# A change to a kernel

A Trainium2 kernel in raw Bass. Each change is traced through the code before it is run; then its result is given, and at the end why.

## The inputs

From the reference program:

~~~python
kernel_name = 'mk_seq_postln_d2_jaxref_r4_0bd434'
~~~

The reference program's inputs, by name, type and shape:

~~~text
L0_attn_x: float32 [2, 2048, 256]
L0_attn_W_in: float32 [1024, 256]
L0_attn_W_conv: float32 [512, 1, 4]
L0_attn_W_xproj: float32 [48, 512]
L0_attn_W_dt: float32 [512, 16]
L0_attn_b_dt: float32 [512]
L0_attn_A_log: float32 [512, 16]
L0_attn_D: float32 [512]
L0_attn_W_out: float32 [256, 512]
L0_ffn_W_in: float32 [2040, 256]
L0_ffn_b_in: float32 [2040]
L0_ffn_W_out: float32 [256, 2040]
L1_attn_Wq: float32 [256, 1024]
L1_attn_Wk: float32 [256, 256]
L1_attn_Wv: float32 [256, 256]
L1_attn_Wo: float32 [1024, 256]
L1_ffn_gate_w: float32 [64, 256]
L1_ffn_w_gate: float32 [64, 192, 256]
L1_ffn_w_up: float32 [64, 192, 256]
L1_ffn_w_down: float32 [64, 256, 192]
~~~

## The kernel

This version passes the check below. Parts that the changes do not touch are left out, as marked.

~~~python
from contextlib import ExitStack
import itertools
import math
import concourse.bass as bass
from concourse import mybir
from concourse.alu_op_type import AluOpType as ALU
ACT = mybir.ActivationFunctionType
F32 = mybir.dt.float32
F32R = mybir.dt.float32r
BF16 = mybir.dt.bfloat16
P = 128
BATCH, LENGTH, DM = 2, 2048, 256
TOKENS = BATCH * LENGTH
# ... lines 14 to 16 left out
    def __init__(self, sem, per=1, ahead=0):
        self.sem, self.per, self.ahead = sem, per, ahead
    def credit(self, eng):
        eng.sem_inc(self.sem, self.ahead * self.per)
    def at(self, rnd, k=None):
        return (rnd + self.ahead) * self.per + (self.per if k is None else k)
class Front:
    def __init__(self, nc, room, shapes, signals, ahead=0):
        self.buf, self.sig, at = {}, {}, 0
# ... lines 26 to 30 left out
                "p (" + " ".join(letters) + ") -> p " + " ".join(letters), **dict(zip(letters, shape)))
            at += size
        for name, per in signals.items():
# ... lines 34 to 40 stand in the diff
    CHUNKS = TOKENS // TC
    PER_SEQ = LENGTH // TC
    NBC = RANK + 2 * NST
    LOW = 64
    PARTS = LOW + NBC
    HALVES = 2
# ... lines 47 to 55 stand in the diff
    SILU_X0_AT, SILU_Z1_AT, SILU_Z0_AT = 14, 16, 1
    SOFT_AT, DELTA_AT = (24, 28), (27, 31)
    U1_AT, U0_AT = 2, 29
    SHARED_AT = (0, 18, 20, 22)
    SKIP_AT = (13, 24)
    y_out_view = y_scr.rearrange("(d p) t -> p d t", p=P)
    xT_view = x_T.rearrange("(k p) t -> p k t", p=P)
    def use_of(kind, k, j=0):
        if kind == "z1":
            return FIRST_USES + USES * k + (DB if k + 1 < CHUNKS else 0) + j - DH
        place = {"x": 0, "xp": DB, "dt": DB + 1, "z0": 2 * DB + 1}[kind] + j
        if k == 0:
            return place
        return FIRST_USES + USES * (k - 1) + place + (DH if kind != "x" else 0)
    sems = []
    with ExitStack() as ctx:
        def sb(name, shape, dt=F32):
            return ctx.enter_context(nc.sbuf_tensor(name, shape, dt))
        def pb(name, shape):
            return ctx.enter_context(nc.psum_tensor(name, shape, F32))
        def tally(name, per=1, ahead=0):
            sems.append(nc.alloc_semaphore(name))
            return Tally(sems[-1], per, ahead)
        w_in = sb("w_in", [P, KD, 2 * DI])
        w_xp = sb("w_xp", [P, DB, PARTS])
        w_dt = sb("w_dt", [RANK, DI])
        taps = sb("taps", [P, DB, TAPS])
        dt_bias = sb("dt_bias", [P, DB])
# ... lines 84 to 90 stand in the diff
        xraw = sb("xraw", [P, DB, TC + TAPS - 1])
        tapped = sb("tapped", [P, 2, TAPS - 1, TC])
# ... lines 93 to 99 stand in the diff
        dBx = sb("dBx", [P, DRIVES, DH, TC])
        h = sb("h", [P, 2, DH, TC])
        hc = sb("hc", [P, 2, DH, TC])
# ... lines 103 to 118 stand in the diff
                return ps_y[:, 1, :]
            return ps_f[:, :]
# ... lines 121 to 123 left out
        sel_ready = tally("sel_ready")
# ... lines 125 to 128 left out
        front_ev = tally("front_ev")
# ... lines 130 to 133 left out
        xc_ready = tally("xc_ready", HALVES)
        sz_ready = tally("sz_ready", HALVES)
        sp_step = tally("sp_step", 3)
# ... lines 137 to 148 stand in the diff
        hc_shared = tally("hc_shared")
        c_taken = tally("c_taken")
# ... lines 151 to 157 stand in the diff
            return q // STEPS % PER_SEQ < PER_SEQ - 1
# ... lines 159 to 164 stand in the diff
        def _(sp_eng):
            def load(sem, *pairs):
                for dst, src in pairs:
                    with nc.allow_non_contiguous_dma(reason="small vectors, once"):
                        sp_eng.dma_start(dst, src).then_inc(sem, 16)
            load(front_ld.sem,
                 (w_in[:, :, :], W_inT.rearrange("(k p) n -> p k n", p=P)),
                 (taps[:, :, :], conv_w.rearrange("(d p) t -> p d t", p=P)))
            load(xt_ld[0].sem, (xt[:, 0, :, :], xT_view[:, :, 0:TC]))
            load(consts.sem,
                 (a_log[:, :, :], A_log.rearrange("(d p) n -> p d n", p=P)),
                 (w_xp[:, :, 0:NBC], W_xprojT.rearrange("(d p) n -> p d n", p=P)),
                 (w_xp[:, :, LOW:], W_xprojT.rearrange("(d p) n -> p d n", p=P)),
                 (w_dt[:, :], W_dtT),
# ... lines 179 to 187 stand in the diff
                    load(xt_ld[c % 2].sem, (xt[:, c % 2, :, :], xT_view[:, :, (c + 2) * TC:(c + 3) * TC]))
                for hv in range(HALVES):
# ... lines 190 to 195 stand in the diff
                    tree_first_loads(sp_eng, tree_front, y_scr, W_outT, ident)
            for hv in range(HALVES):
                sp_eng.wait_ge(y_out[hv].sem, y_out[hv].at(CHUNKS - 1))
        @block.tensor
        def _(pe):
            def freed(use):
                if use:
                    pe.wait_ge(front_ev.sem, use)
# ... lines 204 to 210 left out
            def x_proj(k, hv):
                if hv == 0 and k:
                    freed(use_of("xp", k))
                pe.wait_ge(xc_ready.sem, xc_ready.at(k, hv + 1))
                for d in range(hv * DH, (hv + 1) * DH):
                    last = nc.tensor.matmul(bank("xp", k)[0:PARTS, :], w_xp[:, d, :], xc[:, k % 2, d, :],
                                            start=d == 0, stop=d == DB - 1)
                if hv:
# ... lines 219 to 235 stand in the diff
                if n == 0 and q:
                    pe.wait_ge(ygated.sem, ygated.at(0, HALVES * c + hv))
                for i in range(DH):
                    last = nc.tensor.matmul(ps_y[:, i, :], idn[:, :], hc[:, q % 2, i, :], start=n == 0, stop=n == NST - 1)
                last.then_inc(reduce_done.sem, 1)
            def skip_input(q):
                c, hv, _ = parts_of(q)
                for i in range(DH):
                    d = hv * DH + i
                    nc.tensor.matmul(ps_y[:, i, :], skip[:, d, :], xc[:, c % 2, d, :], start=False, stop=False)
# ... lines 246 to 255 stand in the diff
                if k < CHUNKS:
                    if v in X_AT:
# ... lines 258 to 260 left out
                        in_proj(use_of("x", k, j), k, j)
                    elif v in XP_AT:
                        x_proj(k, XP_AT.index(v))
                    elif v in DT_AT:
# ... lines 265 to 270 left out
            for j in range(DB):
                in_proj(use_of("x", 0, j), 0, j, bank("x", 0, j))
            pe.wait_ge(zeroed.sem, 2)
            pe.wait_ge(consts.sem, 16 * CONSTS)
            for hv in range(HALVES):
                x_proj(0, hv)
            dt_proj(0, 0)
            for d in range(DB):
# ... lines 279 to 287 stand in the diff
            for q in range(UNITS):
                if not (q and shared(q - 1)):
# ... lines 290 to 294 left out
                if q + 1 < UNITS:
# ... lines 296 to 303 left out
        def _(act):
            def exp_tables():
                nc.scalar.preload_act_table_set("natural_log_exp_and_others")
            def evac_x(k, j):
                act.wait_ge(front_ps.sem, use_of("x", k, j) + 1)
                if k:
                    act.wait_ge(halo_done.sem, halo_done.at(k - 1))
# ... lines 311 to 317 stand in the diff
                nc.scalar.activation(delta[:, k % 2, d, :], bank("dt", k, d), ACT.Identity,
                                     bias=dt_bias[:, d:d + 1]).then_inc(front_ev.sem, 1)
            def evac_z(kind, k, j):
                act.wait_ge(front_ps.sem, use_of(kind, k, j) + 1)
                if k:
                    act.wait_ge(ygated.sem, ygated.at(k - 1, j // DH + 1))
                nc.scalar.activation(sz[:, j, :], ps_f[:, :], ACT.Copy).then_inc(front_ev.sem, 1)
            def tap(k, j, t):
                act.wait_ge(front_ev.sem, use_of("x", k, j) + 1)
                if j >= 2 and t == 1:
                    act.wait_ge(conv_step.sem, conv_step.at(k - 1, (j - 1) * (TAPS - 1)))
                nc.scalar.activation(tapped[:, j % 2, t - 1, :] if t else xc[:, k % 2, j, :], xraw[:, j, t:t + TC],
                                     ACT.Copy, scale=taps[:, j, t:t + 1]).then_inc(tap_done.sem, 1)
# ... lines 331 to 335 left out
            def silu_z(c, hv):
                blocks = slice(hv * DH, (hv + 1) * DH)
                act.wait_ge(front_ev.sem, use_of("z1" if hv else "z0", c, (hv + 1) * DH - 1) + 1)
                nc.scalar.activation(sz[:, blocks, :], sz[:, blocks, :], ACT.Silu).then_inc(sz_ready.sem, 1)
            def softplus(k, hv, part):
                rnd = HALVES * k + hv
                if part == 0:
                    act.wait_ge(front_ev.sem, use_of("dt", k, (hv + 1) * DH - 1) + 1)
                    if rnd:
                        act.wait_ge(delta_ready.sem, rnd)
                    ins = nc.scalar.activation(sp[:, :, :], delta[:, k % 2, hv * DH:(hv + 1) * DH, :], ACT.Abs)
                elif part == 1:
                    act.wait_ge(sp_step.sem, sp_step.at(rnd, 1))
                    ins = nc.scalar.activation(sp[:, :, :], sp[:, :, :], ACT.Exp, scale=-1.0)
                else:
# ... lines 351 to 372 stand in the diff
                    act.wait_ge(hc_shared.sem, shared_no[q] - 1)
                nc.scalar.activation(c_sb[:, 0, :], ps_c[:, 0, :], ACT.Copy).then_inc(c_taken.sem, 1)
            def carry(q):
                _, hv, n = parts_of(q)
                act.wait_ge(scan_done.sem, scan_done.at(q))
                nc.scalar.activation(h_in[:, n, hv * DH:(hv + 1) * DH], h[:, q % 2, :, TC - 1], ACT.Copy).then_inc(carry_done.sem, 1)
            act.wait_ge(zeroed.sem, 2)
            for j in range(DB):
                evac_x(0, j)
# ... lines 382 to 390 stand in the diff
            nc.scalar.activation(neg_a[:, :, :], a_log[:, :, :], ACT.Exp).then_inc(nega_step.sem, 1)
            act.wait_ge(nega_step.sem, 1)
            nc.scalar.activation(neg_a[:, :, :], neg_a[:, :, :], ACT.Copy, scale=-1.0).then_inc(nega_step.sem, 1)
            act.wait_ge(nega_step.sem, 2)
            evac_xp(0)
            for hv in range(HALVES):
                for d in range(hv * DH, (hv + 1) * DH):
# ... lines 398 to 415 stand in the diff
                    evac_z("z0", c, DH - 1)
                if v - 1 in Z1_AT:
                    evac_z("z1", c, DH + Z1_AT.index(v - 1))
                if k < CHUNKS:
                    if v - 1 in X_AT:
                        evac_x(k, X_AT.index(v - 1))
                    elif v - 1 in DT_AT:
                        evac_dt(k, DT_AT.index(v - 1))
                    elif v - 1 == Z0_AT[0]:
# ... lines 425 to 437 stand in the diff
                if v == SILU_Z1_AT:
                    if k < CHUNKS:
# ... lines 440 to 442 left out
                if k < CHUNKS:
# ... lines 444 to 450 left out
                    for half, at in enumerate(SOFT_AT):
                        if 0 <= v - at < 3:
                            softplus(k, half, v - at)
        @block.gpsimd
# ... lines 455 to 461 stand in the diff
                    pool.wait_ge(u_ready.sem, u_ready.at(c, hv + 1))
                nc.gpsimd.tensor_tensor(dBx[:, q % DRIVES, :, :], u[:, hv * DH:(hv + 1) * DH, :],
                                        b_all[:, n:n + 1, :].to_broadcast((P, DH, TC)), ALU.mult).then_inc(dbx_done.sem, 1)
            def weigh(q):
                pool.wait_ge(c_taken.sem, shared_no[q])
                pool.wait_ge(scan_done.sem, scan_done.at(q))
                if q >= 2:
                    pool.wait_ge(reduce_done.sem, reduce_done.at(q - 2))
                nc.gpsimd.tensor_tensor(hc[:, q % 2, :, :], h[:, q % 2, :, :], c_sb[:, :, :].to_broadcast((P, DH, TC)),
# ... lines 471 to 477 left out
            def add_tap(k, j, t):
# ... lines 479 to 481 left out
                nc.gpsimd.tensor_tensor(xc[:, k % 2, j, :], xc[:, k % 2, j, :], tapped[:, j % 2, t - 1, :],
                                        ALU.add).then_inc(conv_step.sem, 1)
# ... lines 484 to 493 left out
            pool.sem_inc(dbx_done.sem)
# ... lines 495 to 513 left out
        def _(dve):
            def first_taps():
                for j in range(DB):
                    for t in range(TAPS):
                        if t == 0:
                            dve.wait_ge(front_ev.sem, j + 1)
# ... lines 520 to 525 left out
            def low_parts(k):
                dve.wait_ge(high_done.sem, high_done.at(k))
                nc.vector.tensor_tensor(dbc[LOW:PARTS, k % 2, :], bank("xp", k)[LOW:PARTS, :], dbc[LOW:PARTS, k % 2, :].bitcast(F32),
                                        ALU.subtract).then_inc(front_ev.sem, 1)
            def make_delta(k, hv):
                blocks = slice(hv * DH, (hv + 1) * DH)
                dve.wait_ge(sp_step.sem, sp_step.at(HALVES * k + hv))
                nc.vector.scalar_tensor_tensor(delta[:, k % 2, blocks, :], delta[:, k % 2, blocks, :], 0.0, sp[:, :, :],
                                               ALU.max, ALU.add).then_inc(delta_ready.sem, 1)
            def scan(q):
                c, hv, n = parts_of(q)
                first = c % PER_SEQ == 0
                if not first:
                    dve.wait_ge(carry_done.sem, carry_no[q - STEPS])
                if q >= 2 and carries(q - 2):
                    dve.wait_ge(carry_done.sem, carry_no[q - 2])
                if q >= 2 and shared(q - 2):
                    dve.wait_ge(hc_shared.sem, shared_no[q - 2])
# ... lines 544 to 555 stand in the diff
                if q >= 2:
                    dve.wait_ge(reduce_done.sem, reduce_done.at(q - 2))
                nc.vector.tensor_tensor(hc[:, q % 2, :, :], h[:, q % 2, :, :], ps_c[:, :, :].to_broadcast((P, DH, TC)),
                                        ALU.mult).then_inc(hc_done.sem, 1)
            def gate_out(c, hv):
                dve.wait_ge(reduce_done.sem, STEPS * c + NST * (hv + 1))
# ... lines 562 to 565 left out
                                        ALU.mult).then_inc(ygated.sem, 1)
            nc.vector.memset(xraw[:, :, 0:TAPS - 1], 0.0).then_inc(zeroed.sem, 1)
            nc.vector.memset(w_xp[:, :, NBC:LOW], 0.0).then_inc(zeroed.sem, 1)
# ... lines 569 to 581 stand in the diff
            for q in range(UNITS):
                c, hv, n = parts_of(q)
# ... lines 584 to 589 left out
                if k < CHUNKS:
# ... lines 591 to 603 left out
def tree_first_loads(sp, front, y_scr, W_outT, ident):
    done = front.sig["tree_front"]
    sp.dma_start(front.buf["yt"][:, 0, :, :], y_scr.rearrange("(d p) t -> p d t", p=P)[:, :, 0:512]).then_inc(done.sem, 16)
    sp.dma_start(front.buf["w_out"], W_outT.rearrange("(d p) n -> p d n", p=P)).then_inc(done.sem, 16)
    sp.dma_start(front.buf["idn"], ident).then_inc(done.sem, 16)
def tree_ffn(nc, y_scr, x_rows, F_in, F_bias, F_out, up_paths, up_rights, x2_rows, x2_T, front, qkv_front, Wqk, Wv):
    DI, PAR = 512, 8
    DB = DI // P
    TILES = 4
    TC = TILES * P
    GROUPS = TOKENS // TC
    STEPS = PAR
# ... lines 616 to 633 left out
    with ExitStack() as ctx:
        def sb(name, shape, dt=F32):
            return ctx.enter_context(nc.sbuf_tensor(name, shape, dt))
        def pb(name, shape):
            return ctx.enter_context(nc.psum_tensor(name, shape, F32))
        def tally(name, per=1, ahead=0):
            sems.append(nc.alloc_semaphore(name))
            return Tally(sems[-1], per, ahead)
# ... lines 642 to 666 left out
        ps_c = pb("ps_c2", [P, 2, TC])
# ... lines 668 to 708 left out
        def _(sp):
# ... lines 710 to 719 left out
            def store_x2T(g, half):
                sp.wait_ge(tr_ev.sem, TURN["x2", g, 2 * half + 1] + 1)
                cols = slice(g * TC + half * 2 * P, g * TC + (half + 1) * 2 * P)
                sp.dma_start(x2T_view[:, :, cols], x2T[:, g % 2, :, half * 2 * P:(half + 1) * 2 * P]).then_inc(x2T_out[g % 2].sem, 16)
# ... lines 724 to 729 left out
            for half in range(2):
                some = slice(half * PAR // 2, (half + 1) * PAR // 2)
                for k in range(KD):
                    sp.dma_start(f_in[:, k, some, :, :], f_in_view[:, k, some, :, :]).then_inc(f_in_ld[half].sem, 16)
# ... lines 734 to 756 left out
        def _(pe):
# ... lines 758 to 795 left out
            def counts(n):
# ... lines 797 to 799 left out
                for part in range(2):
                    nc.tensor.matmul(ps_c[:, part, :], up_b[:, part, :], dec[:, n % 2, :], start=True, stop=True).then_inc(cnt_ps.sem, 1)
            def nodes_out(g, j, half):
                pe.wait_ge(masked.sem, masked.at(STEPS * g + (half + 1) * PAR // 2 - 1))
# ... lines 804 to 818 left out
            for p in range(-1, GROUPS):
                for a in range(STEPS):
                    j, half = divmod(a, 2)
# ... lines 822 to 840 left out
        def _(act):
            def take_x1(g, j):
# ... lines 843 to 845 left out
                nc.scalar.activation(x1T[:, g % 2, :, j * P:(j + 1) * P], ps_t[:, :, :], ACT.Copy).then_inc(tr_ev.sem, 1)
            def take_x2(g, j):
# ... lines 848 to 850 left out
                nc.scalar.activation(x2T[:, g % 2, :, j * P:(j + 1) * P], ps_t[:, :, :], ACT.Copy).then_inc(tr_ev.sem, 1)
            def gate(g, a):
                n = STEPS * g + a
                for part in range(2):
# ... lines 855 to 857 left out
                    nc.scalar.activation(acts[:, n % 2, part, :], ps_l[:, part, :], ACT.Silu,
                                         bias=f_bias[:, a, part:part + 1]).then_inc(silu_done.sem, 1)
            act.wait_ge(consts.sem, 16 * NCONST)
            nc.scalar.activation(up_b[:, :, :], up_f[:, :, :], ACT.Copy).then_inc(up_ready.sem, 1)
            for j in range(TILES):
                take_x1(0, j)
            for p in range(-1, GROUPS):
                for a in range(STEPS):
                    j, half = divmod(a, 2)
# ... lines 867 to 876 left out
        def _(pool):
            def inv_std(g, j, aggr, add, pw, mv, rstd, slots):
                n = tile_no(g, j) % slots
                pool.wait_ge(aggr.sem, aggr.at(g, j + 1))
                nc.gpsimd.tensor_tensor(rstd[:, n, :], mv[:, n, 1:2], eps_sb[:, :], ALU.add).then_inc(add.sem, 1)
                pool.wait_ge(add.sem, add.at(g, j + 1))
                nc.gpsimd.tensor_tensor(rstd[:, n, :], rstd[:, n, :], nhalf[:, :], ALU.pow).then_inc(pw.sem, 1)
            def first(g, j):
# ... lines 885 to 901 left out
        def _(dve):
# ... lines 903 to 906 left out
            def norm1_sums(g, j):
# ... lines 908 to 911 left out
                nc.vector.tensor_tensor(r1[:, j, :], rows_bank(g, j), xin[:, g % 2, j, :],
                                        ALU.add).then_inc(sum1.sem, 1)
# ... lines 914 to 922 left out
            def norm2_sums(g, j):
# ... lines 924 to 928 left out
                nc.vector.tensor_tensor(r2[:, n % 2, :], ps_d[:, j % 2, 0:DM], x1[:, g % 3, j, :], ALU.add).then_inc(sum2.sem, 1)
# ... lines 930 to 960 left out
            for p in range(-1, GROUPS):
                for a in range(STEPS):
                    j, half = divmod(a, 2)
# ... lines 964 to 982 left out
HEADS, KV, HD = 16, 4, 64
# ... lines 984 to 994 left out
def qkv(nc, x2_T, rope_t, q_scr, k_scr, v_scr, front, attn_front):
    TC = 512
    CHUNKS = TOKENS // TC
    PAIRS = KV + 1
    PER = TC // P
# ... lines 1000 to 1004 left out
    with ExitStack() as ctx:
        def sb(name, shape, dt=F32):
            return ctx.enter_context(nc.sbuf_tensor(name, shape, dt))
        def pb(name, shape):
            return ctx.enter_context(nc.psum_tensor(name, shape, F32))
        def tally(name, per=1, ahead=0):
            sems.append(nc.alloc_semaphore(name))
            return Tally(sems[-1], per, ahead)
# ... lines 1013 to 1032 left out
        def _(sp):
# ... lines 1034 to 1039 left out
            with sp.Fori(0, CHUNKS // 2) as i:
# ... lines 1041 to 1043 left out
                first = [sp.snap((2 * i + s) * PER) for s in range(2)]
# ... lines 1045 to 1127 left out
def load_keys(sp, front, k_scr, first):
    for half in range(2):
        for eo in range(2):
            rows = slice(half * HD + eo * (HD // 2), half * HD + (eo + 1) * (HD // 2))
# ... lines 1132 to 1136 left out
def load_queries(sp, front, q_scr, first, j):
    for half in range(2):
        for eo in range(2):
            rows = slice(half * HD + eo * (HD // 2), half * HD + (eo + 1) * (HD // 2))
# ... lines 1141 to 1148 left out
def attention(nc, q_scr, k_scr, v_scr, r_scr, ident, causal, attn_T, xs, front, route_front, Wo):
    BAND = 4
    QT = LENGTH // P
    BANDS = QT // BAND
    CW = 512
    CB = CW // P
    UNITS = [(BANDS - 1 - k, k) for k in range(BANDS // 2)]
    NU = len(UNITS)
    CHUNKS = [[(s, j, c) for s in unit for j in range(BAND) for c in range(s + 1)] for unit in UNITS]
    GROUPS = [[(s, kb) for s in unit for kb in range(CB * (s + 1))] for unit in UNITS]
    STEPS = len(CHUNKS[0])
    assert all(len(u) == STEPS for u in CHUNKS + GROUPS)
    PER = NU * STEPS
    TAKE = [CB * (long + 1) + 1 for long, short in UNITS]
    BLOCKS = sum(BAND * s + j + 1 for s in UNITS[0] for j in range(BAND))
    RING = 5
    SLOTS = 4
# ... lines 1166 to 1187 left out
    with ExitStack() as ctx:
        def sb(name, shape, dt=F32):
            return ctx.enter_context(nc.sbuf_tensor(name, shape, dt))
        def pb(name, shape):
            return ctx.enter_context(nc.psum_tensor(name, shape, F32))
        def tally(name, per=1, ahead=0):
            sems.append(nc.alloc_semaphore(name))
            return Tally(sems[-1], per, ahead)
# ... lines 1196 to 1260 left out
        def _(sp):
# ... lines 1262 to 1267 left out
            with sp.Fori(0, NGROUPS) as g:
# ... lines 1269 to 1284 left out
                with sp.Fori(0, GROUP) as j4:
# ... lines 1286 to 1288 left out
                    first = [sp.snap((hx // HEADS) * LENGTH + CW * s) for s in range(BANDS)]
# ... lines 1290 to 1472 left out
        def _(act):
            def exps(hx, k, v):
# ... lines 1475 to 1484 left out
                nc.scalar.activation(probs[:, k, at:at + n, :], ps_s[:, u % RING, 0:n * P], ACT.Exp, bias=negm[:, tile, :],
                                     scale=-1.0,
# ... lines 1487 to 1594 left out
MAXG = TOKENS * TOPK // P + EXPERTS + SPARE
# ... lines 1596 to 1623 left out
def route(nc, attn_T, x2_rows, gate_wT, before, iota_e, v_first, base, e_base, iota_g, incl, limit, shift, full, lin, spare, lane,
# ... lines 1625 to 1627 left out
    STEPS = 9
    SLOTS = 4
    sems = front.sems()
    w_o, idn, front_ld = front.buf["w_o"], front.buf["idn"], front.sig["front_ld3c"]
    with ExitStack() as ctx:
        def sb(name, shape, dt=F32):
            return ctx.enter_context(nc.sbuf_tensor(name, shape, dt))
        def pb(name, shape):
            return ctx.enter_context(nc.psum_tensor(name, shape, F32))
        def tally(name, per=1, ahead=0):
            sems.append(nc.alloc_semaphore(name))
            return Tally(sems[-1], per, ahead)
# ... lines 1640 to 1643 left out
        at = sb("at", [P, SLOTS, AB, P])
# ... lines 1645 to 1693 left out
        first = sb("first", [P, MAXG])
# ... lines 1695 to 1706 left out
        square, part = (small[:, 192 + 16 * n:194 + 16 * n].rearrange("p (h o) -> p h o", o=1) for n in range(2))
# ... lines 1708 to 1744 left out
        def _(sp):
            def load(t):
                rows, slot = slice(t * P, (t + 1) * P), t % SLOTS
# ... lines 1748 to 1914 left out
        def _(dve):
# ... lines 1916 to 2065 left out
            nc.vector.tensor_tensor(away[:, :], away[:, :], region[:, :], ALU.add).then_inc(plan_step.sem, 1)
# ... lines 2067 to 2069 left out
            nc.vector.tensor_tensor(first[:, :], first[:, :], away[:, :], ALU.add).then_inc(plan_step.sem, 1)
            plan_after(26)
            nc.vector.tensor_tensor(rows_sb[:, 0, :], fits[:, :], row[:, :], ALU.mult).then_inc(plan_step.sem, 1)
            nc.vector.tensor_scalar(plan_sb[:, MAXG:2 * MAXG], first[0:1, :], float(XROWS - P), None, ALU.min).then_inc(plan_step.sem, 1)
# ... lines 2074 to 2091 left out
def experts(nc, xs, plan_sb, rounds_sb, idn, weights_front, rows_front, W_guT, W_downT, y8, x3_rows, rows_in):
# ... lines 2093 to 2100 left out
    with ExitStack() as ctx:
        def sb(name, shape, dt=F32):
            return ctx.enter_context(nc.sbuf_tensor(name, shape, dt))
        def pb(name, shape):
            return ctx.enter_context(nc.psum_tensor(name, shape, F32))
        def tally(name, per=1, ahead=0):
            sems.append(nc.alloc_semaphore(name))
            return Tally(sems[-1], per, ahead)
# ... lines 2109 to 2212 left out
        def _(act):
# ... lines 2214 to 2218 left out
            def take_x(g, b):
                act.wait_ge(tx.sem, tx.at(g))
                nc.scalar.activation(xT[:, b, :, :], ps_x[:, b, 0:KD, :], ACT.Copy).then_inc(xT_ev.sem, 1)
# ... lines 2222 to 2224 left out
            def take_h(g, b):
                act.wait_ge(th.sem, th.at(g))
                nc.scalar.activation(hT[:, b, :, :], ps_h[0:H2, b, 0:2, :], ACT.Copy).then_inc(hT_ev.sem, 1)
# ... lines 2228 to 2275 left out
        def _(dve):
            def direct(g, s, loads):
                dve.wait_ge(x_ld[s].sem, 16 * loads)
                dve.wait_ge(y_freed.sem, y_freed.at(g - R))
                nc.vector.scalar_tensor_tensor(place[:, s, :], xr[:, s, DM:DM + 1], rows_sb[:, 0, bass.ds(g, 1)],
                                               rows_sb[:, 1, bass.ds(g, 1)], ALU.mult, ALU.add).then_inc(placed.sem, 1)
# ... lines 2282 to 2284 left out
            def scale(g, s):
# ... lines 2286 to 2300 left out
def combine(nc, y8, x3_rows, out, rows_in, idn):
    SLOTS = SUM_SLOTS
# ... lines 2303 to 2307 left out
    with ExitStack() as ctx:
        def sb(name, shape, dt=F32):
            return ctx.enter_context(nc.sbuf_tensor(name, shape, dt))
        def tally(name, per=1, ahead=0):
            sems.append(nc.alloc_semaphore(name))
            return Tally(sems[-1], per, ahead)
# ... lines 2314 to 2322 left out
        part = sb("part6", [P, 2, 1])
# ... lines 2324 to 2341 left out
        def _(sp):
            for t in range(SLOTS, NT):
                s, rows = t % SLOTS, slice(t * P, (t + 1) * P)
                sp.wait_ge(low_done.sem, low_done.at(t - SLOTS))
                sp.wait_ge(high_ps.sem, high_ps.at(t - SLOTS))
                sp.dma_start(parts[:, s, 0:TOPK, :], y_view[rows, :, :]).then_inc(in_ld[s].sem, 16)
                sp.dma_start(parts[:, s, TOPK, :], x3_rows[rows, :]).then_inc(in_ld[s].sem, 16)
# ... lines 2349 to 2359 left out
        def _(act):
            def inv_std(t):
                h = t % 2
                act.wait_ge(aggr.sem, aggr.at(t))
                nc.scalar.activation(log[:, h, :], mv[:, h, 1:2], ACT.Ln, bias=eps_sb[:, :]).then_inc(log_done.sem, 1)
# ... lines 2365 to 2367 left out
                nc.scalar.activation(guess[:, h, :], log[:, h, :], ACT.Exp, scale=-0.5).then_inc(guessed.sem, 1)
# ... lines 2369 to 2384 left out
        def _(dve):
# ... lines 2386 to 2390 left out
            def add_mid(t):
                h = t % 2
                dve.wait_ge(low_done.sem, low_done.at(t))
                nc.vector.tensor_tensor(mid[:, h, :], low[:, h, 0, :], low[:, h, 1, :], ALU.add).then_inc(mid_done.sem, 1)
            def add_high(t):
# ... lines 2396 to 2398 left out
                nc.vector.tensor_tensor(r4[:, t % 3, :], ps_r[:, h, 0:DM], mid[:, h, :], ALU.add).then_inc(summed.sem, 1)
# ... lines 2400 to 2406 left out
            def norm_square(t):
                h = t % 2
                dve.wait_ge(guessed.sem, guessed.at(t))
                nc.vector.tensor_scalar(square[:, h, :], mv[:, h, 1:2], EPS, guess[:, h, :], ALU.add, ALU.mult).then_inc(newton.sem, 1)
# ... lines 2411 to 2450 left out
    nc.all_engine_barrier()
def layers(nc, x_T, x_rows, W_inT, conv_w, W_xprojT, W_dtT, b_dt, A_log, D_skip, W_outT, F_in, F_bias, F_out, Wqk, Wv,
           Wo, gate_wT, W_guT, W_downT, sel_bc, ident, rope_t, causal, before, iota_e, v_first, base, e_base,
# ... lines 2454 to 2459 stand in the diff
    q_scr = scratch("q_scr", (BATCH * 2 * HEADS, HD // 2, LENGTH))
    k_scr = scratch("k_scr", (BATCH * 2 * KV, HD // 2, LENGTH))
    v_scr = scratch("v_scr", (TOKENS, KV * HD))
    r_scr = scratch("r_scr", (2, P, 8))
    attn_T = scratch("attn_T", (HEADS * HD, TOKENS))
    x3_rows = scratch("x3_rows", (TOKENS, DM))
    xs = scratch("xs", (XROWS, ROW))
    y8 = scratch("y8", (VMAX + 8 * P, DM))
# ... lines 2468 to 2474 stand in the diff
        attn_front = attention_front_of(nc, room_a)
        qkv(nc, x2_T, rope_t, q_scr, k_scr, v_scr, qkv_front, attn_front)
        route_front = route_front_of(nc, room_b)
        attention(nc, q_scr, k_scr, v_scr, r_scr, ident, causal, attn_T, xs, attn_front, route_front, Wo)
# ... lines 2479 to 2488 left out
def constants():
# ... lines 2490 to 2492 left out
    RANK, NST = 16, 16
    n = np.arange(2 * NST)
    sel = np.zeros((64 + RANK + 2 * NST, 2 * NST, P), f)
# ... lines 2496 to 2504 left out
        part, row = divmod(node + 1, P)
        row = row if part else row - 1
        up_rights[row, part] = 0
        at = node
# ... lines 2509 to 2522 left out
    return dict(
        sel_bc=sel, ident=np.eye(P, dtype=f), rope_t=rope,
# ... lines 2525 to 2529 left out
def kernel(**inputs):
# ... lines 2531 to 2541 left out
    given = dict(
        x_T=x.T, x_rows=x, W_inT=a("L0_attn_W_in").T, conv_w=a("L0_attn_W_conv").reshape(512, 4),
        W_xprojT=a("L0_attn_W_xproj").T, W_dtT=a("L0_attn_W_dt").T, b_dt=a("L0_attn_b_dt"), A_log=a("L0_attn_A_log"),
        D_skip=a("L0_attn_D"), W_outT=a("L0_attn_W_out").T, F_in=nodes(a("L0_ffn_W_in")).transpose(3, 0, 1, 2),
# ... lines 2546 to 2559 left out
~~~

## The check

Each version is built for the chip and then run in the instruction-level simulator with its race detector on. The run must end, and the outputs must be finite and agree with the reference within bounds. A version can fail by a data race, a semaphore race, a deadlock, NaN or inf, wrong values, a read of memory that it has not written, or a refusal by the build. The simulator fills memory that was never written with NaN and refuses most reads of bytes that still belong to an earlier tile.

## Change 1, to the kernel above

~~~diff
--- before.py
+++ after.py
@@ -34,7 +34,7 @@
             self.sig[name] = Tally(nc.alloc_semaphore(name), per, ahead)
     def sems(self):
         return [t.sem for t in self.sig.values()]
-def mamba(nc, x_T, W_inT, conv_w, W_xprojT, W_dtT, b_dt, A_log, D_skip, sel_bc, ident, y_scr, tree_front, W_outT):
+def mamba(nc, x_T, W_inT, conv_w, W_xprojT, W_dtT, b_dt, A_log, D_skip, sel_bc, ident, b_scr, y_scr, tree_front, W_outT):
     DI, NST, RANK, TAPS = 512, 16, 16, 4
     DB = DI // P
     TC = 512
@@ -47,9 +47,10 @@
     DH = DB // HALVES
     STEPS = HALVES * NST
     UNITS = CHUNKS * STEPS
-    RING, DRIVES = 3, 3
+    PAIRS, DRIVES = 2, 3
+    PIECES = 4
+    PER_PIECE = NST // PIECES
     FIRST_USES, USES = 2 * DB + 1 + DH, 3 * DB + 1
-    B_AHEAD = 4
     X_AT, Z1_AT, XP_AT, LOW_AT, DT_AT, Z0_AT = (1, 3, 5, 7), (9, 11), (16, 18), 20, (21, 23, 25, 27), (29, 31)
     TAP_AT = tuple(3 * j + 3 + h for j in range(DB) for h in range(2))
     ADD_AT = tuple(3 * j + a for j in range(DB) for a in (5, 6, 6))
@@ -84,7 +85,7 @@
         a_log = sb("a_log", [P, DB, NST])
         neg_a = sb("neg_a", [P, DB, NST])
         d_skip = sb("d_skip", [P, DB])
-        sel = sb("sel", [PARTS, 2 * NST, P], F32R)
+        sel = sb("sel", [PARTS, NST, P], F32R)
         idn = sb("idn1", [P, P])
         skip = sb("skip", [P, DB, P])
         xt = sb("xt", [P, 2, KD, TC])
@@ -93,7 +94,7 @@
         xc = sb("xc", [P, 2, DB, TC])
         sz = sb("sz", [P, DB, TC])
         dbc = sb("dbc", [PARTS, 2, TC], F32R)
-        dt_in = sb("dt_in", [RANK, TC])
+        dt_b = sb("dt_b", [RANK + NST, TC])
         sp = sb("sp", [P, DH, TC])
         delta = sb("delta", [P, 2, DB, TC])
         u = sb("u", [P, DB, TC])
@@ -103,16 +104,16 @@
         b_all = sb("b_all", [P, NST, TC])
         yg = sb("yg", [P, HALVES, DH, TC])
         h_in = sb("h_in", [P, NST, DB])
+        first_a = sb("first_a", [P, HALVES, NST])
         c_sb = sb("c_sb", [P, 1, TC])
-        sel_in = b_all[0:PARTS, :, :].rearrange("p n t -> p (n t)")[:, 0:2 * NST * P].rearrange("p (n q) -> p n q", q=P)
+        sel_in = b_all[0:PARTS, :, :].rearrange("p n t -> p (n t)")[:, 0:NST * P].rearrange("p (n q) -> p n q", q=P)
         ps_y = pb("ps_y", [P, DH, TC])
-        ps_a = pb("ps_a", [P, RING, TC])
-        ps_b = pb("ps_b", [P, TC])
+        ps_a = pb("ps_a", [P, PAIRS, DH, TC])
         ps_c = pb("ps_c", [P, 1, TC])
         ps_f = pb("ps_f", [P, TC])
         def bank(kind, k, j=0):
             if k == 0 and kind == "x" and j:
-                return ps_a[:, j - 1, :]
+                return ps_a[:, (j - 1) // DH, (j - 1) % DH, :]
             if k == 0 and kind == "xp":
                 return ps_y[:, 0, :]
             if k == 0 and kind == "dt" and j % 2 == 0:
@@ -137,12 +138,16 @@
         delta_ready = tally("delta_ready", HALVES)
         u_ready = tally("u_ready", HALVES)
         first_drive = tally("first_drive")
-        b_ready = tally("b_ready", NST)
-        b_taken = tally("b_taken", NST)
+        dt_taken = tally("dt_taken")
+        b_out = tally("b_out", 16)
+        b_ld = [tally("b_ld%d" % i, 16) for i in range(PIECES)]
+        cleared = tally("cleared")
+        first_a_done = tally("first_a_done")
+        entered = tally("entered")
         c_ready = tally("c_ready")
         dA_ready = tally("dA_ready", DH)
         dbx_done = tally("dbx_done")
-        scan_done = tally("scan_done", DH)
+        scan_done = tally("scan_done")
         carry_done = tally("carry_done")
         pool_seen = tally("pool_seen1")
         hc_done = tally("hc_done")
@@ -151,7 +156,7 @@
         reduce_done = tally("reduce_done")
         ygated = tally("ygated", HALVES)
         y_out = [tally("y_out0", 16), tally("y_out1", 16)]
-        CONSTS = 9
+        CONSTS = 8
         def parts_of(q):
             return q // STEPS, q // NST % HALVES, q % NST
         def carries(q):
@@ -159,6 +164,7 @@
         def shared(q):
             return q % STEPS in SHARED_AT
         shared_no = list(itertools.accumulate([int(shared(q)) for q in range(UNITS)]))
+        enter_no = list(itertools.accumulate([int(q // STEPS % PER_SEQ > 0) for q in range(UNITS)], initial=0))
         carry_no = list(itertools.accumulate([int(carries(q)) for q in range(UNITS)]))
         block = ctx.enter_context(nc.Block())
         @block.sync
@@ -179,9 +185,23 @@
                  (dt_bias[:, :], b_dt.rearrange("(d p) -> p d", p=P)),
                  (d_skip[:, :], D_skip.rearrange("(d p) -> p d", p=P)),
                  (idn[:, :], ident),
-                 (sel_in[:, 0:NST, :], sel_bc[:, 0:NST, :]),
-                 (sel_in[:, NST:, :], sel_bc[:, NST:, :]))
+                 (sel_in[:, :, :], sel_bc[:, NST:, :]))
             load(xt_ld[1].sem, (xt[:, 1, :, :], xT_view[:, :, TC:2 * TC]))
+            def store_b(k):
+                sp_eng.wait_ge(dt_taken.sem, dt_taken.at(k))
+                sp_eng.dma_start(b_scr[k % 2], dt_b[RANK:, :]).then_inc(b_out.sem, 16)
+                sp_eng.wait_ge(b_out.sem, b_out.at(k))
+            def spread_b(k, i):
+                if k:
+                    sp_eng.wait_ge(dbx_done.sem, dbx_done.at((k - 1) * STEPS + NST + PER_PIECE * (i + 1) - 1))
+                rows = slice(PER_PIECE * i, PER_PIECE * (i + 1))
+                sp_eng.dma_start(b_all[:, rows, :].rearrange("p n t -> p (n t)"),
+                                 b_scr[k % 2:k % 2 + 1, rows, :].rearrange("o n t -> o (n t)").to_broadcast((P, PER_PIECE * TC))
+                                 ).then_inc(b_ld[i].sem, 16)
+            store_b(0)
+            sp_eng.wait_ge(sel_ready.sem, 1)
+            for i in range(PIECES):
+                spread_b(0, i)
             for c in range(CHUNKS):
                 if c + 2 < CHUNKS:
                     sp_eng.wait_ge(front_ps.sem, use_of("z1", c, DB - 1) + 1)
@@ -190,6 +210,10 @@
                     sp_eng.wait_ge(ygated.sem, ygated.at(c, hv + 1))
                     sp_eng.dma_start(y_out_view[:, hv * DH:(hv + 1) * DH, c * TC:(c + 1) * TC],
                                      yg[:, hv, :, :]).then_inc(y_out[hv].sem, 16)
+                    if hv == 0 and c + 1 < CHUNKS:
+                        store_b(c + 1)
+                        for i in range(PIECES):
+                            spread_b(c + 1, i)
                 if c == CHUNKS // 2:
                     for hv in range(HALVES):
                         sp_eng.wait_ge(y_out[hv].sem, y_out[hv].at(0))
@@ -219,17 +243,11 @@
                     last.then_inc(front_ps.sem, 1)
             def dt_proj(k, d):
                 freed(use_of("dt", k, d) - int(k == 0 and d > 0))
-                nc.tensor.matmul(bank("dt", k, d), w_dt[:, d * P:(d + 1) * P], dt_in[:, :],
+                nc.tensor.matmul(bank("dt", k, d), w_dt[:, d * P:(d + 1) * P], dt_b[0:RANK, :],
                                  start=True, stop=True).then_inc(front_ps.sem, 1)
-            def spread_b(c, n):
-                if n == 0:
-                    pe.wait_ge(front_ev.sem, use_of("xp", c) + 1)
-                if c or n:
-                    pe.wait_ge(b_taken.sem, b_taken.at(c, n))
-                nc.tensor.matmul(ps_b[:, :], sel[:, n, :], dbc[:, c % 2, :], start=True, stop=True).then_inc(b_ready.sem, 1)
             def spread_c(q):
                 c, _, n = parts_of(q)
-                nc.tensor.matmul(ps_c[:, 0, :], sel[:, NST + n, :], dbc[:, c % 2, :],
+                nc.tensor.matmul(ps_c[:, 0, :], sel[:, n, :], dbc[:, c % 2, :],
                                  start=True, stop=True).then_inc(c_ready.sem, 1)
             def sum_states(q):
                 c, hv, n = parts_of(q)
@@ -246,10 +264,6 @@
             def front(q):
                 c, hv, n = parts_of(q)
                 k, v = c + 1, q % STEPS
-                if hv == 0 and n + B_AHEAD < NST:
-                    spread_b(c, n + B_AHEAD)
-                elif hv and k < CHUNKS and n + B_AHEAD >= NST:
-                    spread_b(k, n + B_AHEAD - NST)
                 if v in Z1_AT:
                     j = DH + Z1_AT.index(v)
                     in_proj(use_of("z1", c, j), c, DB + j)
@@ -279,9 +293,9 @@
                 if d + 1 < DB:
                     dt_proj(0, d + 1)
                 if d == 0:
-                    pe.wait_ge(sel_ready.sem, 2)
+                    pe.wait_ge(sel_ready.sem, 1)
+                    pe.wait_ge(front_ev.sem, use_of("xp", 0) + 1)
                     spread_c(0)
-                spread_b(0, d)
             for j in range(DH):
                 in_proj(use_of("z0", 0, j), 0, DB + j)
             pe.wait_ge(skip_ready.sem, DB)
@@ -311,7 +325,9 @@
                 nc.scalar.activation(xraw[:, j, TAPS - 1:], bank("x", k, j), ACT.Copy).then_inc(front_ev.sem, 1)
             def evac_xp(k):
                 act.wait_ge(front_ps.sem, use_of("xp", k) + 1)
-                nc.scalar.activation(dt_in[:, :], bank("xp", k)[0:RANK, :], ACT.Copy)
+                if k:
+                    act.wait_ge(b_out.sem, b_out.at(k - 1))
+                nc.scalar.activation(dt_b[:, :], bank("xp", k)[0:RANK + NST, :], ACT.Copy).then_inc(dt_taken.sem, 1)
                 nc.scalar.activation(dbc[:, k % 2, :], bank("xp", k)[0:PARTS, :], ACT.Copy).then_inc(high_done.sem, 1)
             def evac_dt(k, d):
                 act.wait_ge(front_ps.sem, use_of("dt", k, d) + 1)
@@ -351,22 +367,33 @@
                     act.wait_ge(sp_step.sem, sp_step.at(rnd, 2))
                     ins = nc.scalar.activation(sp[:, :, :], sp[:, :, :], ACT.Ln, bias=1.0)
                 ins.then_inc(sp_step.sem, 1)
-            def take_b(c, n):
-                act.wait_ge(b_ready.sem, b_ready.at(c, n + 1))
-                if c:
-                    act.wait_ge(dbx_done.sem, STEPS * (c - 1) + NST + n + 1)
-                nc.scalar.activation(b_all[:, n, :], ps_b[:, :], ACT.Copy).then_inc(b_taken.sem, 1)
-            def decay(s):
-                if s >= UNITS * DH:
+            def decay(q, i):
+                if q >= UNITS:
                     return
-                c, hv, n = parts_of(s // DH)
-                d = hv * DH + s % DH
-                if n == 0 and s % DH == 0:
+                c, hv, n = parts_of(q)
+                d = hv * DH + i
+                if n == 0 and i == 0:
                     act.wait_ge(delta_ready.sem, delta_ready.at(c, hv + 1))
-                if s >= RING:
-                    act.wait_ge(scan_done.sem, s - RING + 1)
-                nc.scalar.activation(ps_a[:, s % RING, :], delta[:, c % 2, d, :], ACT.Exp,
+                if q >= PAIRS:
+                    act.wait_ge(scan_done.sem, scan_done.at(q - PAIRS))
+                nc.scalar.activation(ps_a[:, q % PAIRS, i, min(i, 1):], delta[:, c % 2, d, min(i, 1):], ACT.Exp,
                                      scale=neg_a[:, d, n:n + 1]).then_inc(dA_ready.sem, 1)
+            def first_decays(c, hv):
+                d = hv * DH + 1
+                nc.scalar.activation(first_a[:, hv, :], neg_a[:, d, :], ACT.Exp,
+                                     scale=delta[:, c % 2, d, 0:1]).then_inc(first_a_done.sem, 1)
+            def enter(q):
+                if q >= UNITS or q // STEPS % PER_SEQ == 0:
+                    return
+                c, hv, n = parts_of(q)
+                if n == 0:
+                    first_decays(c, hv)
+                    act.wait_ge(first_a_done.sem, enter_no[q] // NST + 1)
+                act.wait_ge(carry_done.sem, carry_no[q - STEPS])
+                act.wait_ge(dbx_done.sem, dbx_done.at(q))
+                cell = dBx[:, q % DRIVES, 1, 0:1]
+                nc.scalar.activation(cell, h_in[:, n, hv * DH + 1:hv * DH + 2], ACT.Identity, bias=cell,
+                                     scale=first_a[:, hv, n:n + 1]).then_inc(entered.sem, 1)
             def take_c(q):
                 act.wait_ge(c_ready.sem, c_ready.at(q))
                 if shared_no[q] > 1:
@@ -382,9 +409,7 @@
             act.wait_ge(tap_done.sem, DH * TAPS)
             silu_x(0, 0)
             act.wait_ge(consts.sem, 16 * CONSTS)
-            for part in range(2):
-                half = slice(part * NST, (part + 1) * NST)
-                nc.scalar.activation(sel[:, half, :], sel_in[:, half, :], ACT.Copy).then_inc(sel_ready.sem, 1)
+            nc.scalar.activation(sel[:, :, :], sel_in[:, :, :], ACT.Copy).then_inc(sel_ready.sem, 1)
             act.wait_ge(tap_done.sem, DB * TAPS)
             silu_x(0, 1)
             exp_tables()
@@ -398,18 +423,16 @@
                     evac_dt(0, d)
                 for part in range(3):
                     softplus(0, hv, part)
-                for n in range(hv * DH, (hv + 1) * DH):
-                    take_b(0, n)
                 if hv == 0:
-                    for s in range(RING):
-                        decay(s)
+                    for i in range(DH):
+                        decay(0, i)
             for d in range(DB):
                 nc.scalar.activation(skip[:, d, :], idn[:, :], ACT.Copy, scale=d_skip[:, d:d + 1]).then_inc(skip_ready.sem, 1)
             evac_z("z0", 0, 0)
             for q in range(UNITS):
                 c, hv, n = parts_of(q)
                 k, v = c + 1, q % STEPS
-                decay(DH * q + RING)
+                decay(q + 1, 0)
                 if shared(q):
                     take_c(q)
                 if v == 0:
@@ -425,13 +448,10 @@
                         evac_z("z0", k, 0)
                     if v - 1 == XP_AT[1]:
                         evac_xp(k)
-                decay(DH * q + RING + 1)
+                decay(q + 1, 1)
+                enter(q + 1)
                 if carries(q):
                     carry(q)
-                if hv == 0 and n + B_AHEAD < NST:
-                    take_b(c, n + B_AHEAD)
-                elif hv and k < CHUNKS and n + B_AHEAD >= NST:
-                    take_b(k, n + B_AHEAD - NST)
                 if v == SILU_Z0_AT:
                     silu_z(c, 0)
                     exp_tables()
@@ -455,7 +475,7 @@
         def _(pool):
             def drive(q):
                 c, hv, n = parts_of(q)
-                pool.wait_ge(b_taken.sem, b_taken.at(c, n + 1))
+                pool.wait_ge(b_ld[n // PER_PIECE].sem, b_ld[n // PER_PIECE].at(c))
                 if q >= DRIVES:
                     pool.wait_ge(scan_done.sem, scan_done.at(q - DRIVES))
                 if n == 0:
@@ -544,12 +564,14 @@
                 elif q >= 2 and shared(q - 1):
                     dve.wait_ge(hc_done.sem, q - 1 - shared_no[q - 2])
                 dve.wait_ge(dbx_done.sem, dbx_done.at(q))
-                for i in range(DH):
-                    s, d = q * DH + i, hv * DH + i
-                    dve.wait_ge(dA_ready.sem, s + 1)
-                    nc.vector.tensor_tensor_scan(h[:, q % 2, i, :], ps_a[:, s % RING, :], dBx[:, q % DRIVES, i, :],
-                                                 0.0 if first else h_in[:, n, d:d + 1], ALU.mult, ALU.add
-                                                 ).then_inc(scan_done.sem, 1)
+                dve.wait_ge(dA_ready.sem, dA_ready.at(q))
+                if not first:
+                    dve.wait_ge(entered.sem, enter_no[q] + 1)
+                nc.vector.tensor_tensor_scan(h[:, q % 2, :, :].rearrange("p i t -> p (i t)"),
+                                             ps_a[:, q % PAIRS, :, :].rearrange("p i t -> p (i t)"),
+                                             dBx[:, q % DRIVES, :, :].rearrange("p i t -> p (i t)"),
+                                             0.0 if first else h_in[:, n, hv * DH:hv * DH + 1], ALU.mult, ALU.add
+                                             ).then_inc(scan_done.sem, 1)
             def weigh(q):
                 dve.wait_ge(c_ready.sem, c_ready.at(q))
                 dve.wait_ge(scan_done.sem, scan_done.at(q))
@@ -569,13 +591,16 @@
             dve.wait_ge(zeroed.sem, 2)
             dve.wait_ge(front_ld.sem, 32)
             first_taps()
+            for pair in range(PAIRS):
+                nc.vector.memset(ps_a[:, pair, 1, 0:1], 0.0).then_inc(cleared.sem, 1)
+            dve.wait_ge(cleared.sem, PAIRS)
             low_parts(0)
             make_delta(0, 0)
             dve.wait_ge(delta_ready.sem, delta_ready.at(0, 1))
             dve.wait_ge(xc_ready.sem, xc_ready.at(0, 1))
             nc.vector.tensor_tensor(u[:, 0:DH, :], delta[:, 0, 0:DH, :], xc[:, 0, 0:DH, :], ALU.mult).then_inc(u_ready.sem, 1)
             dve.wait_ge(u_ready.sem, u_ready.at(0, 1))
-            dve.wait_ge(b_taken.sem, b_taken.at(0, 1))
+            dve.wait_ge(b_ld[0].sem, b_ld[0].at(0))
             nc.vector.tensor_tensor(dBx[:, 0, :, :], u[:, 0:DH, :], b_all[:, 0:1, :].to_broadcast((P, DH, TC)),
                                     ALU.mult).then_inc(first_drive.sem, 1)
             dve.wait_ge(first_drive.sem, 1)
@@ -2454,6 +2479,7 @@
            iota_g, incl, limit, shift, full, lin, spare, lane, up_paths, up_rights, out):
     def scratch(name, shape, dt=F32):
         return nc.dram_tensor(name, shape, dt).ap()
+    b_scr = scratch("b_scr", (2, 16, 512))
     y_scr = scratch("y_scr", (512, TOKENS))
     x2_rows = scratch("x2_rows", (TOKENS, DM))
     x2_T = scratch("x2_T", (DM, TOKENS))
@@ -2468,7 +2494,7 @@
     with ExitStack() as ctx:
         room_a = ctx.enter_context(nc.sbuf_tensor("room_a", [P, ROOM], F32))
         tree_front = tree_front_of(nc, room_a)
-        mamba(nc, x_T, W_inT, conv_w, W_xprojT, W_dtT, b_dt, A_log, D_skip, sel_bc, ident, y_scr, tree_front, W_outT)
+        mamba(nc, x_T, W_inT, conv_w, W_xprojT, W_dtT, b_dt, A_log, D_skip, sel_bc, ident, b_scr, y_scr, tree_front, W_outT)
         room_b = ctx.enter_context(nc.sbuf_tensor("room_b", [P, ROOM], F32))
         qkv_front = qkv_front_of(nc, room_b)
         tree_ffn(nc, y_scr, x_rows, F_in, F_bias, F_out, up_paths, up_rights, x2_rows, x2_T, tree_front, qkv_front, Wqk, Wv)
~~~

### Trace

1. Hunks in order.
- `mamba` gains `b_scr`. `RING` becomes `PAIRS=2`; `PIECES=4` and `PER_PIECE=4` are new; `B_AHEAD` goes.
- `sel` shrinks to [112,16,128]. `dt_in` becomes `dt_b` [32,TC]. `first_a` is added. `sel_in` covers 16 rows. `ps_a` grows from 3 banks to 4, `ps_b` goes, and `bank` is re-indexed.
- Tallies: `b_ready` and `b_taken` go. `dt_taken`, `b_out`, four `b_ld`, `cleared`, `first_a_done` and `entered` come. `scan_done` drops to one per unit. `CONSTS` becomes 8. `enter_no` is added.
- SP gains `store_b` and `spread_b`. PE loses `spread_b`.
- ACT: `evac_xp` fills `dt_b`; `decay(q,i)`, `first_decays` and `enter` are new; `take_b` goes.
- Pool's `drive` waits on `b_ld`. DVE does one scan over 1024 columns, plus memsets of two PSUM cells.

2. Space. PSUM: `ps_y` 2 + `ps_a` 4 + `ps_c` 1 + `ps_f` 1 = 8 banks of 2 KiB, exactly full. SBUF: `sel` loses 8 KiB per partition and `first_a` adds 128 B. Seven semaphores more; the total is not printed.

3. CONSTS. The loads are a_log, w_xp, w_xp, w_dt, dt_bias, d_skip, idn, sel_in: eight, so 128 is reached. PE and ACT both use `16 * CONSTS`, and both `sel_ready` waits ask for 1, which matches the single copy.

4. Is B in `dt_b[RANK:]`? `w_xp[:, :, 0:NBC]` holds 16 dt, 16 B and 16 C rows, so rows 16..31 are B in full fp32. `sel_bc[:, NST:]` is the C half and `spread_c` indexes `n`. Consistent.

5. First B load. SP waits `dt_taken` ≥ 1, stores [16,512] to `b_scr[0]`, waits `b_out` ≥ 16, then reads it back; the Trainium skill's DMA page says only the completion semaphore orders such a pair, and it is used. `sel_in` aliases 16·128 = 2048 columns, exactly piece 0 (4·512). SP waits `sel_ready` ≥ 1 before `spread_b(0, 0)`, so ACT's read is over. The source is [1,2048] broadcast to 128 partitions, with a contiguous last dim and a destination that names each element once.

6. Middle chunk, k=1. `store_b(1)` follows ygated(0,1) and waits `dt_taken` ≥ 2, which `evac_xp(1)` gives in step v=19; that ACT work waits `b_out` ≥ 16, long met. Piece 0 waits `dbx_done` ≥ 20, piece 3 ≥ 32: the last readers of those rows in chunk 0. `drive(32)` waits `b_ld[0]` ≥ 32. That needs only drives up to 19, so no circle. Piece 3 waits for drive 31 and serves drive 44.
 Could `store_b(2)` overwrite `b_scr[0]` while a spread still reads it? `spread_b(1,3)` has waited for drives of chunk 0, which waited for their `b_ld`. Ordered.
 Each `b_ld[i]` has one DMA in flight, so no mixed counts. The last chunk skips the block through `c + 1 < CHUNKS`.

7. Removed PE wait. `spread_b` waited on `use_of("xp")`; who now protects `dbc` for `spread_c` of chunk k? `dt_proj(k,0)` calls `freed(use_of("dt",k,0))`, and that index is the xp index plus one, so `front_ev` includes `low_parts(k)`. It runs at v=21, before `spread_c(32k)` on the same queue. For k=0 a direct wait on 5 is added. `dt_b` for the same matmul: `low_parts` follows `high_done`, which ACT signals after the `dt_b` copy.
 Rewriting `dt_b` in `evac_xp(k)` follows `front_ps` of `x_proj(k)`, issued after the older `dt_proj`s on PE.

8. The PSUM cells. `ps_a[:, pair, 1, 0:1]` is memset after `first_taps`, whose waits reach `front_ev` ≥ 4, so the startup x banks (0,0), (0,1), (1,0) have been evacuated. It is a 4-byte write, legal for VectorE. DVE waits `cleared` ≥ 2 before `make_delta(0,0)`. `decay(0,0)` waits `delta_ready`, so no ACT write meets the memset in one bank, and `decay(1,·)` comes later still on ACT. `min(i, 1):` makes block 1 write columns 1..511, so column 0 stays 0 and is written before any scan. Nothing writes those banks again from PE.

9. Scan. Flattened [P,1024]: h at column 512 = 0·state + dBx[1,0]. With `first`, that is the correct zero-state start. Otherwise `enter` has replaced dBx[1,0] by exp(A·delta0)·h_in + dBx[1,0], the right recurrence. Reading two banks in one instruction is allowed per the Trainium skill's advanced-details page. `carry` takes column TC−1 of both blocks, still right.

10. Counts. `dA_ready.at(q)` = 2q+2 with two increments per unit. `decay(2)` waits `scan_done` ≥ 1; `decay(q+1)` waits scan q−1, so ACT writes one pair while DVE reads the other: different banks. At q = 255 the `q >= UNITS` guards return.
 `enter_no` starts at 0. Chunk 1: `enter(32)` gives `first_a_done` wait 0//16+1 = 1, and `enter(48)` gives 16//16+1 = 2. Scan 32 waits `entered` ≥ 1. Chunk 4 skips both sides; chunk 5's unit 160 has enter_no 96, so the wait is 7, after six calls. Correct.

11. Data for `enter`. `first_decays` reads `delta[...,0:1]`: `decay(q+1,0)` earlier in the same iteration waited `delta_ready` for that half. `h_in` from unit q−32 is covered by `carry_done`. `cell` is covered by `dbx_done.at(q)`. Pool's reuse of the slot waits scan_done(q−3), and scan waited `entered`, so the in-place write is ordered. Operands are [P,1] SBUF pointers with Identity, the form `evac_dt` uses for bias.

12. New ACT wait on Pool: can it close a cycle? At iteration q ACT needs drive(q+1). Drive needs scan(q−2), `u_ready` and `b_ld`. Scan q needs `enter(q)`, from the prior iteration. A Pool `weigh(q)` placed before that drive needs `take_c(q)`, issued earlier in iteration q, and scan q. Taps sit at v=3,4 and their adds at 5,6,6, so an add waits only for taps of earlier iterations. Drive 32 needs u for k at `U0_AT` 29, after softplus at 24–26 and delta at 27. Pool's loop itself is among the left-out lines, so its exact order stays unseen; the printed slots leave no cycle.

13. Weighing. No fault follows from the printed lines. The riskiest new access is the in-place `cell` write in dBx between Pool and DVE, closed by `dve.wait_ge(entered.sem, enter_no[q] + 1)` together with `act.wait_ge(dbx_done.sem, dbx_done.at(q))`. The residual risk is a stall through Pool's unseen order, or a builder rule on the broadcast. Forecast: the version should pass.

Verdict before the run: it passes the check (chance of passing: 85 in 100).

### Result

The version passed the check.

## Why change 1 passed

A near version deadlocked:

~~~text
DeadlockException: Deadlock detected!
simulate(): machine quiescent with 21 timeline(s) still parked — deadlock:
  Core 0: DVE waits for ACT, ACT waits for DVE.
  The program has branches, so an instruction said to be still to come may never run.
  Core 0: DVE is stuck at I-6919 (TensorScalarPtr, kernel.py:570): entered (Sem129) is 96 and must be >= 97. ACT I-3418 (Activation, kernel.py:395) would add 1, but comes 166 instructions after I-3116, where ACT is stuck; 95 more instructions would add to it.
  Core 0: ACT is stuck at I-3116 (Activation, kernel.py:379): scan_done (Sem1
~~~

From that version to this one:

~~~diff
--- before.py
+++ after.py
@@ -165,5 +165,5 @@
             return q % STEPS in SHARED_AT
         shared_no = list(itertools.accumulate([int(shared(q)) for q in range(UNITS)]))
-        enter_no = list(itertools.accumulate([int(q // STEPS % PER_SEQ > 0) for q in range(-1, UNITS)], initial=0))[1:]
+        enter_no = list(itertools.accumulate([int(q // STEPS % PER_SEQ > 0) for q in range(UNITS)], initial=0))
         carry_no = list(itertools.accumulate([int(carries(q)) for q in range(UNITS)]))
         block = ctx.enter_context(nc.Block())
~~~

The fragile spot is the count by which DVE's scan waits for the carried-in state. ACT calls `enter(q)` once per unit whose chunk does not start a sequence, and scan `q` waits on `enter_no[q] + 1`. With `initial=0` over `range(UNITS)`, `enter_no[q]` counts only the calls before `q`, so the wait asks for `q`'s own call. `PER_SEQ` is 4 and `STEPS` 32: units 32 to 127 give 96 calls, `enter_no[127]` is 95, and the last scan asks for 96.

The near version starts at `range(-1, UNITS)`. In Python -1 // 32 is -1 and -1 % 4 is 3, so the phantom unit counts as entered and every entry is one higher. Scan 32 then asks for 2, which `enter(33)` can supply, since ACT runs one unit ahead. At unit 127 nothing runs ahead: units 128 to 159 begin a new sequence and skip `enter`. DVE asks for 97 and holds 96, exactly the message. ACT's next call is for unit 160, behind a `decay` that likely waits on `scan_done` of unit 127; the message is cut there. Its one plus 95 more increments are the second sequence's 96 calls.

The deciding rule comes from the code and the message: a wait may ask only for increments that do not depend on the waiter getting past that wait.

On a chip. No chip run of this version is shown, and a pass in the simulator leaves that open.

The trace in hindsight. The forecast was right. Step 10 decided it: `enter_no` starts at 0, chunk 1's first scan asks for 1, and unit 160's `first_a_done` wait is 7. Step 12 completed it by following ACT's wait on Pool's drive. Step 10 stopped short of units 127 and 255, the ends of the two sequences, where no later call can hide an off-by-one, but its formula gives 96 and 192 there, as many as have been signalled. Step 12's order on Pool rested on left-out lines; the pass settles for the simulator that no stall follows. It also settles the builder doubt of step 13 about the broadcast load, and the semaphore total that step 2 could not form.

To carry over. When a wait value comes from a running count of a conditional signal, recount it at the last unit before the signal pauses: earlier units can hide a count one too high because the signaller runs ahead.
